# A change to a kernel

A Trainium2 kernel in raw Bass. Each change is traced through the code before it is run; then its result is given, and at the end why.

## The inputs

From the reference program:

~~~python
kernel_name = 'mk_sandwich_d1_jaxref_r4_e4b3e1'
~~~

The reference program's inputs, by name, type and shape:

~~~text
L0_attn_x: float32 [8, 512, 256]
L0_attn_W_qkv: float32 [768, 256]
L0_attn_W_o: float32 [256, 256]
L0_attn_W_LTM: float32 [16, 16, 16]
L0_attn_V_gs: float32 [16]
L0_attn_V_T0: float32 [16]
L0_attn_beta_tau: float32 [16]
L0_attn_beta_gm: float32 [16]
L0_attn_C_ch: float32 [16]
L0_attn_gamma: float32 [16]
L0_attn_alpha_ppd: float32 [1]
L0_attn_IC_threshold: float32 [1]
L0_ffn_W_fc: float32 [1024, 256]
L0_ffn_W_proj: float32 [256, 1024]
~~~

## The kernel

This version passes the check below. Parts that the changes do not touch are left out, as marked.

~~~python
from contextlib import ExitStack
import numpy as np
import concourse.bass as bass
from concourse import mybir
F32 = mybir.dt.float32
F32R = mybir.dt.float32r
BF16 = mybir.dt.bfloat16
ALU = mybir.AluOpType
ACT = mybir.ActivationFunctionType
AX = mybir.AxisListType
B, L, D, H, DK, F = 8, 512, 256, 16, 16, 1024
P = 128
# ... lines 13 to 25 left out
STEPS, BETA, THRESHOLD = 5, 0.9, 1.0
# ... lines 27 to 48 left out
def build(nc, x, w_qkv, w_o, w_fc, w_proj, w_ltm, head_params, shared_params, ident, head_mask, pick, out):
    ctx = ExitStack()
    with ctx:
# ... lines 52 to 72 left out
        gvt = sb("gvt", [P, HALVES])
        rch = sb("rch", [P, HALVES])
        ret = sb("ret", [P, HALVES * DK])
        coef = sb("coef", [P, HALVES * DK])
        wblk = sb("wblk", [P, HALVES, DK, HH])
        summer = sb("summer", [P, HALVES, 4, GRP, 4 * HH])
        eps_sb = sb("eps_sb", [P, 3])
        ksum = sb("ksum", [P, KT, H])
        stats = [sb(f"stats{i}", [P, TILES, 6]) for i in range(4)]
        moments = [sb(f"moments{i}", [P, TILES, 2]) for i in range(4)]
        dev = [sb(f"dev{i}", [P, TILES]) for i in range(4)]
        rdev = [sb(f"rdev{i}", [P, TILES]) for i in range(4)]
        nmr = sb("nmr", [P, TILES])
        squares = {n: sb(f"squares{n}", [P, TILES]) for n in (1, 2, 3, 4)}
        spread = {n: sb(f"spread{n}", [P, TILES]) for n in (1, 4)}
        twice_mean = sb("twice_mean", [P, TILES])
        eight = sb("eight", [P, TILES])
        tail_nmr = sb("tail_nmr", [P, TILES])
        passed = sb("passed", [P, TILES, D])
        total = {n: sb(f"total{n}", [P, TILES]) for n in (1, 4)}
        minus_mean = {4: sb("minus_mean4", [P, TILES])}
        minus_mean_x = [sb(f"minus_mean_x{i}", [P, TILES]) for i in range(3)]
        minus_half = sb("minus_half", [P, TILES])
        xa = sb("xa", [P, TILES, D])
        xf = sb("xf", [P, KT, L])
        xt = sb("xt", [P, 2, KT, L], F32R)
        kc = sb("kc", [P, L])
        ksq = sb("ksq", [P, L])
        kdev = sb("kdev", [P, TILES * HH])
        krd = sb("krd", [P, TILES * HH])
        krx = sb("krx", [P, TILES, DK, HH])
        kf = sb("kf", [P, L])
        qf = sb("qf", [P, HALVES, L])
        vf = sb("vf", [P, HALVES, L])
        vrep = sb("vrep", [P, NV, L])
        v_rows = nc.dram_tensor("v_rows", (2 * HALVES, P, L), F32, kind="Internal").ap()
        state = sb("state", [P, NS, 2, L])
        prod = sb("prod", [P, NZ, 2, L])
        yt = sb("yt", [P, HALVES, L])
        oo = sb("oo", [P, TILES, D])
        x1 = [sb(f"x1_{i}", [P, TILES, D]) for i in range(2)]
        x1f = sb("x1f", [P, KT, L])
        x1t = sb("x1t", [P, 2, KT, L], F32R)
        hr = sb("hr", [P, 2, L])
        ht = sb("ht", [P, FT, L])
        yf = sb("yf", [P, TILES, D])
        spk = sb("spk", [P, TILES, D])
        sign = sb("sign", [P, 2, STEPS, 2, D], BF16)
        drive_sb = sb("drive_sb", [P, STEPS])
        ident_b = sb("ident_b", [P, P], BF16)
        wfc_raw = ht[:, :, :].rearrange("p f l -> p (f l)")[:, 0:KT * F].rearrange("p (t n) -> p t n", t=KT)
        wqkv_raw = state[:, :, :, :].rearrange("p z i l -> p (z i l)")[:, 0:KT * 3 * D].rearrange(
            "p (t n) -> p t n", t=KT)
        p_u = [ps(f"p_u{i}", [P, L]) for i in range(NU)]
        p_k = ps("p_k", [P, L])
        p_y = ps("p_y", [P, L])
        p_a = ps("p_a", [P, L])
        p_c = [ps(f"p_c{i}", [P, L]) for i in range(2)]
        S = {name: sem(name) for name in """
            x_in wv_in wkq_in params_in tables_in weights_in again_in out_done
            setup_ready setup_exp wv_high wv_low wk_high wk_low wq_high wq_low wide_high wide_low
            halves_set ones_ready wv_mean wv_centred wkq_mean wkq_centred wide_mean wide_copied wide_centred wo_mean wo_centred tables_done setup_step
            n1_stats n1_sum n1_mean n1_var n1_dev n1_step n1_done  xt_turned xt_done xt_high xt_low
            k_proj k_sq k_var k_dev k_rdev k_spread k_scale k_done k_bank  v_proj v_done  q_proj q_done
            v_out hebb_done state_done prod_done sum_done y_done
            o_proj o_done n2_var n2_dev n2_step n2_done x1_done
            n3_var n3_dev n3_step n3_done  x1_turned x1t_done x1t_high x1t_low
            up_done relu_done h_done down_done yf_done
            sign_done count_done spk_done n4_stats n4_mean n4_var n4_dev n4_step n4_offset n4_done pool_step res_done
            tail_out tail_x1 tail_var2 tail_dev2 tail_var3 tail_dev3 tail_n3 tail_turned tail_high tail_low tail_up tail_relu tail_h
            tail_down tail_prod tail_var4 tail_dev4 tail_offset tail_norm4 tail_sum tail_res tail_step""".split()}
        v_in = [sem(f"v_in{i}") for i in range(NV)]
        def at(value):
            return max(value, 0) if isinstance(value, int) else value
        def run(iteration):
            iteration(0, True, False, False, True)
            iteration(1, True, True, False, True)
            iteration(2, True, True, True, True)
            for g in range(3, B - 1):
                iteration(g, True, True, True, True)
            iteration(B - 1, True, True, True, False)
        def tokens(u):
            return slice(u * P, (u + 1) * P)
        def heads_inside(a):
            return a.rearrange("(h e) n -> e h n", e=DK)
        def heads_first(w):
            return w.rearrange("p (c h e) -> p c h e", h=HH, e=DK)
        def heads_last(w):
            return w.rearrange("p (c e h) -> p c h e", h=HH, e=DK)
        def by_tile(a, b):
            return a[b * L:(b + 1) * L, :].rearrange("(u p) d -> p u d", p=P)
        LAST = B - 1
        def pair_cols(pair):
            return slice(2 * pair * P, 2 * (pair + 1) * P)
        def part(bank, i):
            return bank[:, i * D:(i + 1) * D]
        turn_bank = [p_a, p_y]
        TAIL_SET = {2: 1, 3: 2, 4: 1}
        up_bank = [p_u[2], p_k, p_u[0], p_u[1]]
        down_bank = [p_a, p_y, p_u[2], p_k]
        PASSES = ((0, 0), (0, 1), (1, 0))
        block = ctx.enter_context(nc.Block())
        @block.sync
        def _(sp):
            w_rows = w_qkv.rearrange("(t p) n -> p t n", p=P)
            sp.dma_start(xa[:, :, :], by_tile(x, 0)).then_inc(S["x_in"], 16)
            sp.dma_start(ident_sb[:, :], ident).then_inc(S["tables_in"], 16)
            sp.dma_start(wqkv_raw[:, :, 2 * D:3 * D], w_rows[:, :, 2 * D:3 * D]).then_inc(S["wv_in"], 16)
            sp.dma_start(wqkv_raw[:, :, 0:2 * D], w_rows[:, :, 0:2 * D]).then_inc(S["wkq_in"], 16)
            sp.dma_start(wfc_raw, w_fc.rearrange("(t p) n -> p t n", p=P)).then_inc(S["weights_in"], 16)
            sp.dma_start(wo_sb[:, :, :], w_o.rearrange("(t p) n -> p t n", p=P)).then_inc(S["weights_in"], 16)
            sp.dma_start(wproj_sb[:, :, :], w_proj.rearrange("(t p) n -> p t n", p=P)).then_inc(S["weights_in"], 16)
            def load_x(b):
                sp.wait_ge(S["xt_turned"], at(KT * b))
                sp.dma_start(xa[:, :, :], by_tile(x, b)).then_inc(S["x_in"], 16)
            def store_v(b, half):
                sp.wait_ge(S["v_done"], at(2 * b + half + 1))
                sp.dma_start(v_rows[(2 * b + half) % 4], vf[:, half, :]).then_inc(S["v_out"], 16)
            def spread_v(b, s):
                half, features = step_features(s)
                if s % HS == 0:
                    sp.wait_ge(S["v_out"], 16 * (2 * b + half + 1))
                for i, d in enumerate(features):
                    n = 2 * (SLOTS * b + s) + i
                    sp.wait_ge(S["hebb_done"], at(n - NV + 1))
                    rows = v_rows[(2 * b + half) % 4, d * HH:(d + 1) * HH, :]
                    sp.dma_start(vrep[:, n % NV, :], rows.unsqueeze(0).broadcast_to([DK, HH, L])).then_inc(
                        v_in[n % NV], 16)
            def store_out(b):
                sp.wait_ge(S["res_done"], at(b + 1))
                sp.dma_start(by_tile(out, b), x1[b % 2][:, :, :]).then_inc(S["out_done"], 16)
            def load_again(b):
                sp.wait_ge(S["out_done"], at(16 * (b - 1)))
                sp.dma_start(x1[b % 2][:, :, :], by_tile(x, b)).then_inc(S["again_in"], 16)
            load_x(1)
            store_v(0, 0)
            for g in range(B):
                for s in range(SLOTS):
                    spread_v(g, s)
                    if s == 4: store_v(g, 1)
                    if s == 2 and g >= 3: store_out(g - 3)
                    if s == 5 and g >= 1: load_again(g - 1)
                    if s == 6 and g == LAST:
                        sp.wait_ge(S["xt_turned"], KT * B)
                        sp.dma_start(xa[:, :, :], by_tile(x, LAST)).then_inc(S["again_in"], 16)
                    if s == 13 and g < B - 1: store_v(g + 1, 0)
                    if s == 12 and g < B - 2: load_x(g + 2)
            store_out(B - 3)
            store_out(B - 2)
            for u in range(TILES):
                if u < TILES - 1:
                    sp.wait_ge(S["tail_sum"], u + 1)
                else:
                    sp.wait_ge(S["tail_res"], 1)
                row = LAST * L + u * P
                sp.dma_start(out[row:row + P, :], xa[:, u, :]).then_inc(S["out_done"], 16)
            sp.wait_ge(S["out_done"], 16 * (LAST + TILES))
        @block.tensor
        def _(pe):
            def turn_x(b, t):
                pe.wait_ge(S["k_done"], at(2 * b))
                pe.wait_ge(S["xt_done"], at(KT * b + t))
                pe.wait_ge(S["n1_done"], at(TILES * (b + 1)))
                for u in range(TILES):
                    last = pe.transpose(p_a[:, tokens(u)], xa[:, u, t * P:(t + 1) * P], ident_sb[:, :])
                last.then_inc(S["xt_turned"], 1)
            def project(b, first_col, done, bank=p_a):
                for t in range(KT):
                    for i, j in PASSES:
                        last = pe.matmul(bank[:, :], wqkv_s[:, i, t, first_col:first_col + P], xt[:, j, t, :],
                                         start=(t == i == j == 0), stop=(t == KT - 1 and i == 1))
                last.then_inc(S[done], 1)
            def project_v(b, half):
                pe.wait_ge(S["xt_low"], at(KT * (b + 1)))
                pe.wait_ge(S["k_done"], at(2 * b + half))
                if half == 0: pe.wait_ge(S["x1t_done"], at(KT * (b - 1) - 1))
                project(b, 2 * D + half * P, "v_proj")
            def project_k(b, half):
                pe.wait_ge(S["v_done"], at(2 * b + half + 1))
                project(b, D + half * P, "k_proj")
            def project_q(b, half):
                pe.wait_ge(S["k_dev"], at(2 * b + half + 1))
                project(b, half * P, "q_proj")
            def key_variance(b, half):
                pe.wait_ge(S["k_sq"], at(2 * b + half + 1))
                for u in range(TILES):
                    last = pe.matmul(p_a[:, u * HH:(u + 1) * HH], ksq[:, u * P:(u + 1) * P], mean_sb[:, :],
                                     start=True, stop=True)
                last.then_inc(S["k_var"], 1)
            def key_scale(b, half):
                pe.wait_ge(S["k_spread"], at(2 * b + half + 1))
                if b > 0 or half > 0: pe.wait_ge(S["q_done"], 2 * b + half + 1)
                for u in range(TILES):
                    scale = krx[:, u, :, :].rearrange("p e h -> p (e h)")
                    last = pe.transpose(p_a[:, tokens(u)], scale, ident_sb[:, :])
                last.then_inc(S["k_scale"], 1)
            def sums(b, m):
                half, dl = m // 4, m % 4
                if dl == 0:
                    pe.wait_ge(S["y_done"], at(2 * b + half))
                    pe.wait_ge(S["q_done"], at(2 * b + half + 1))
                    pe.matmul(p_y[:, :], wblk[:, half, :, :].rearrange("p d h -> p (d h)"), qf[:, half, :],
                              start=True, stop=False, skip_group_check=True)
                if b == LAST and m == HS - 1:
                    pe.wait_ge(S["prod_done"], SLOTS * B - 1)
# ... lines 278 to 310 left out
            def turn_x1(b, t):
                pe.wait_ge(S["n3_done"], at(TILES * (b + 1)))
                pe.wait_ge(S["k_done"], min(2 * (b + 2), 2 * B))
                pe.wait_ge(S["xt_done"], min(KT * (b + 3), KT * B))
# ... lines 315 to 362 left out
            pe.wait_ge(S["wv_in"], 16)
            column_means(p_u[0][:, 0:D], wqkv_raw[:, :, 2 * D:3 * D], "wv_mean")
            pe.wait_ge(S["wkq_in"], 16)
            column_means(p_u[1][:, 0:2 * D], wqkv_raw[:, :, 0:2 * D], "wkq_mean")
            pe.wait_ge(S["tables_in"], 32)
# ... lines 368 to 378 left out
            def iteration(g, now, before, two_before, after):
                b, b1, b2 = g + 1, g - 1, g - 2
                for s in range(SLOTS):
                    if g == 0 and s == 1:
                        pe.wait_ge(S["weights_in"], 48)
# ... lines 384 to 392 left out
                    if before and s in (0, 1): sums(b1, 6 + s)
                    if now and s >= 4 and s % 2 == 0: sums(g, (s - 4) // 2)
                    if now:
                        if s == 0: project_v(g, 1)
                        if s == 1: project_k(g, 1)
                        if s == 1 and two_before: up(b2, 7)
                        if s == 2: key_variance(g, 1)
                    if before and s == 2:
# ... lines 401 to 405 left out
                    if two_before and 3 <= s < 7: down(b2, s - 3, before)
# ... lines 407 to 412 left out
                    if two_before and s == 8: count_spikes(b2, 0)
                    if two_before and after and s == 10: count_spikes(b2, 1)
                    if before and s == 9:
                        turn_x1(b1, 0)
                        turn_x1(b1, 1)
                    if after and not before and s == 11: key_variance(b, 0)
                    if after and not before and s == 13: key_scale(b, 0)
                    if before and after:
# ... lines 421 to 440 left out
            def tail_out(pair):
                pe.wait_ge(S["y_done"], 2 * B)
# ... lines 443 to 483 left out
        def _(act):
            act.dma_start(wt[:, :], heads_inside(w_ltm)).then_inc(S["params_in"], 16)
            act.dma_start(hp[:, :, :].rearrange("p n t -> p (n t)"),
                          heads_inside(head_params.rearrange("p n t -> p (n t)"))).then_inc(S["params_in"], 16)
            act.dma_start(shp[:, :], shared_params).then_inc(S["params_in"], 16)
            act.dma_start(mask_sb[:, :], heads_inside(head_mask)).then_inc(S["tables_in"], 16)
            act.wait_ge(S["setup_ready"], 1)
            nc.scalar.activation(zt[:, :], absv[:, :], ACT.Exp, scale=-1.0).then_inc(S["setup_exp"], 1)
            def deviation(n, b):
                act.wait_ge(S[f"n{n}_var"], at(b + 1))
                eps = eps_sb[:, 0:1] if n < 4 else eps_sb[:, 2:3] if b == LAST - 1 else eps_sb[:, 1:2]
                nc.scalar.activation(dev[n - 1][:, :], squares[n][:, :], ACT.Sqrt, bias=eps, scale=1.0 / D).then_inc(
                    S[f"n{n}_dev"], 1)
            def total_x(b):
                act.wait_ge(S["x_in"], 16 * (b + 1))
                for u in range(TILES):
                    last = nc.scalar.activation(passed[:, u, :], xa[:, u, :], ACT.Identity, accum_out=total[1][:, u:u + 1])
# ... lines 501 to 504 left out
            def squares_x(b):
                act.wait_ge(S["n1_mean"], b + 1)
                for u in range(TILES):
                    last = nc.scalar.activation(passed[:, u, :], xa[:, u, :], ACT.Square, bias=minus_mean_x[b % 3][:, u:u + 1],
# ... lines 509 to 524 left out
            def norm1(b):
                norm(1, b, xa, xa, "x_in", 16 * (b + 1))
# ... lines 527 to 566 left out
            def squares_x1(b):
                act.wait_ge(S["n1_mean"], b + 1)
                act.wait_ge(S["x1_done"], b + 1)
                for u in range(TILES):
                    last = nc.scalar.activation(passed[:, u, :], x1[b % 2][:, u, :], ACT.Square,
                                                bias=minus_mean_x[b % 3][:, u:u + 1], accum_out=squares[3][:, u:u + 1])
                last.then_inc(S["n3_var"], 1)
# ... lines 574 to 589 left out
            def signs(b, pair, first=0, count=STEPS):
                act.wait_ge(S["yf_done"], at(TILES * b + 2 * (pair + 1)))
                act.wait_ge(S["count_done"], at(2 * (b - 1) + pair + 1))
                for j in range(first, first + count):
                    last = nc.scalar.activation(sign[:, pair, j, :, :], yf[:, 2 * pair:2 * pair + 2, :], ACT.Sign,
                                                bias=drive_sb[:, j:j + 1], scale=BELOW_ONE)
                if first + count == STEPS: last.then_inc(S["sign_done"], 1)
# ... lines 597 to 628 left out
                S["n1_mean"], 1)
            norm1(0)
            act.wait_ge(S["wv_centred"], 1)
            nc.scalar.copy(wqkv_s[:, 0, :, 2 * D:3 * D], wqkv_raw[:, :, 2 * D:3 * D]).then_inc(S["wv_high"], 1)
            copy_xt(0, 0)
            copy_xt(0, 1)
            act.wait_ge(S["wkq_centred"], 1)
            for t in range(KT):
                last = nc.scalar.copy(heads_last(wqkv_s[:, 0, t, D:2 * D]), heads_first(wqkv_raw[:, t, D:2 * D]))
            last.then_inc(S["wk_high"], 1)
            for t in range(KT):
                last = nc.scalar.copy(heads_last(wqkv_s[:, 0, t, 0:D]), heads_first(wqkv_raw[:, t, 0:D]))
            last.then_inc(S["wq_high"], 1)
            copy(p_c[0][:, :], vf[:, 0, :], "v_proj", 1, "v_done")
            square_k(0, 0)
            key_deviation(0, 0)
            spread_k(0, 0)
            act.wait_ge(S["setup_ready"], 2)
            nc.scalar.activation(ret[:, :], goc[:, :], ACT.Exp, scale=-1.0)
            nc.scalar.activation(signm[:, :], marg[:, :], ACT.Tanh).then_inc(S["setup_exp"], 1)
            copy(p_c[1][:, :], qf[:, 0, :], "q_proj", 1, "q_done")
            def iteration(g, now, before, two_before, after):
                b, b1, b2 = g + 1, g - 1, g - 2
                for s in range(SLOTS):
                    if g == 0 and s in (3, 4):
                        copy(p_c[s - 3][:, :], hr[:, s - 3, :], "wide_mean", s - 2, "wide_copied")
                    if g == 0 and s == 9:
                        act.wait_ge(S["wide_centred"], 2)
                        nc.scalar.copy(wfc_s[:, 0, :, :], wfc_raw).then_inc(S["wide_high"], 1)
                    if g == 0 and s == 15: centre_out()
                    if s == 0:
                        if after: total_x(b)
                        if now: copy_v(g, 1)
                        if two_before: hidden(b2, 6)
                    if s == 1:
                        if now: square_k(g, 1)
                        if two_before: hidden(b2, 7)
                    if s == 2:
                        if before: copy_y(b1, 1)
                        if now: key_deviation(g, 1)
                        if after:
                            squares_x(b)
                            deviation(1, b)
                    if s == 3:
                        if before:
                            copy_o(b1, 0)
                            copy_o(b1, 1)
                        if now: copy_q(g, 1)
                        if before:
                            squares_o(b1)
                            deviation(2, b1)
                    if s == 4:
                        if now: spread_k(g, 1)
                        if after: norm1(b)
                        if two_before: copy_yf(b2, 0)
                    if s == 5:
# ... lines 685 to 699 stand in the diff
                        if before: norm(3, b1, x1[b1 % 2], oo, "x1_done", b1 + 1)
                    if s == 9:
                        if two_before and after: total_count(b2, 0)
                        if two_before and not after: copy_count(b2, 0)
                        if before:
                            copy_x1t(b1, 0)
                            copy_x1t(b1, 1)
                        if two_before and after: signs(b2, 1, 0, 2)
                        if two_before and not after: signs(b2, 1)
                    if s == 10:
                        if after: copy_v(b, 0)
                        if two_before and after: signs(b2, 1, 2, 3)
                        if after: square_k(b, 0)
                        if two_before and after:
                            squares_count(b2, 0)
                            total_count(b2, 1)
                            squares_count(b2, 1)
                        if not after:
                            hidden(b1, 0)
                            hidden(b1, 1)
                    if s == 11:
                        if now: copy_y(g, 0)
                        if two_before and after: deviation(4, b2)
                        if after: key_deviation(b, 0)
                        if before and after:
                            hidden(b1, 0)
                            hidden(b1, 1)
                        if before: hidden(b1, 2)
                        if not after: hidden(b1, 3)
                    if s == 12 and not after:
                        hidden(b1, 4)
                        hidden(b1, 5)
                    if s == 13:
                        if after:
                            copy_q(b, 0)
                            spread_k(b, 0)
                        if before and after:
                            hidden(b1, 3)
                            hidden(b1, 4)
                        if not after:
                            hidden(b1, 6)
                            hidden(b1, 7)
                            copy_count_last()
                    if s == 14 and two_before and after: norm4(b2)
                    if before and after and s == 15: hidden(b1, 5)
                    if not after:
                        if s == 15: copy_yf(b1, 0)
            run(iteration)
            def tail_deviation(n, first, count, number):
                act.wait_ge(S[f"tail_var{n}"], number)
                tiles = slice(first, first + count)
                eps = eps_sb[:, 2:3] if n == 4 else eps_sb[:, 0:1]
                k = TAIL_SET[n]
                nc.scalar.activation(dev[k][:, tiles], moments[k][:, tiles, 1], ACT.Sqrt, bias=eps).then_inc(
                    S[f"tail_dev{n}"], 1)
            def tail_norm4(u):
# ... lines 756 to 768 left out
            deviation(4, LAST - 2)
# ... lines 770 to 781 left out
            deviation(4, LAST - 1)
# ... lines 783 to 787 left out
        def _(dve):
# ... lines 789 to 806 left out
            def scales(n, b):
                dve.wait_ge(S[f"n{n}_dev"], at(b + 1))
                dve.wait_ge(S[f"n{n}_done"], at(TILES * b))
                v.reciprocal(rdev[n - 1][:, :], dev[n - 1][:, :]).then_inc(S[f"n{n}_step"], 1)
            def mean_out():
                dve.wait_ge(S["weights_in"], 48)
# ... lines 813 to 852 left out
            dve.wait_ge(S["params_in"], 48)
# ... lines 854 to 860 left out
            statistics(1, 0, xa, "x_in", 16)
            moments_of(1, 0)
            scales(1, 0)
# ... lines 864 to 873 left out
            dve.wait_ge(S["tables_in"], 32)
            dve.wait_ge(S["wkq_in"], 16)
# ... lines 876 to 889 left out
            def low_weights(first_col, high, low):
                cols = slice(first_col, first_col + D)
                dve.wait_ge(S[high], 1)
                for t in range(KT):
                    last = v.tensor_tensor(heads_last(wqkv_s[:, 1, t, cols]), heads_first(wqkv_raw[:, t, cols]),
                                           heads_last(wqkv_s[:, 0, t, cols]).bitcast(F32), ALU.subtract)
                last.then_inc(S[low], 1)
            def series(*terms):
                for n in terms:
                    step(v.scalar_tensor_tensor(t2[:, :], t2[:, :], 1.0 / n, t1[:, :], ALU.add, ALU.mult))
            series(13, 11)
            low_weights(D, "wk_high", "wk_low")
            series(9)
            low_weights(0, "wq_high", "wq_low")
            series(7, 5, 3)
            step(v.scalar_tensor_tensor(t2[:, :], t2[:, :], 1.0, t0[:, :], ALU.add, ALU.mult))
            step(v.tensor_scalar(t2[:, :], t2[:, :], 2.0, None, ALU.mult))
            step(v.scalar_tensor_tensor(sp_v[:, :], vn[:, :], 0.0, t2[:, :], ALU.max, ALU.add))
            step(v.reciprocal(rch[:, :], hp[:, 4, :]))
            for half in range(HALVES):
                hs = slice(half * DK, (half + 1) * DK)
                step(v.tensor_scalar(t0[:, hs], sp_v[:, hs], hp[:, 2, half:half + 1], None, ALU.mult))
                v.tensor_scalar(goc[:, hs], t0[:, hs], rch[:, half:half + 1], None, ALU.mult)
                last = v.tensor_scalar(marg[:, hs], t0[:, hs], shp[:, 1:2], shp[:, 0:1], ALU.subtract, ALU.mult)
            last.then_inc(S["setup_ready"], 1)
            key_reciprocal(0, 0)
            step(v.tensor_scalar(t1[:, :], zt[:, :], 1.0, None, ALU.add))
            step(v.reciprocal(t1[:, :], t1[:, :]))
            step(v.scalar_tensor_tensor(t2[:, :], vn[:, :], 0.0, zt[:, :], ALU.is_ge, ALU.max))
            step(v.tensor_tensor(t1[:, :], t1[:, :], t2[:, :], ALU.mult))
            norm_k(0, 0)
            dve.wait_ge(S["setup_exp"], 2)
            def tables():
                for half in range(HALVES):
                    hs = slice(half * DK, (half + 1) * DK)
                    step(v.scalar_tensor_tensor(t0[:, hs], sp_v[:, hs], hp[:, 3, half:half + 1], t1[:, hs], ALU.mult,
                                                ALU.mult))
                for half in range(HALVES):
                    hs = slice(half * DK, (half + 1) * DK)
                    step(v.scalar_tensor_tensor(coef[:, hs], signm[:, hs], hp[:, 5, half:half + 1], t0[:, hs], ALU.mult,
                                                ALU.mult))
                mask = mask_sb[:, :].unsqueeze(1)
                for half in range(HALVES):
                    hs = slice(half * DK, (half + 1) * DK)
                    v.tensor_tensor(wblk[:, half, :, :], mask.broadcast_to([P, DK, HH]),
                                    wt[:, hs].unsqueeze(2).broadcast_to([P, DK, HH]), ALU.mult)
                    for dl in range(4):
                        by_group = coef[:, hs].rearrange("p (g l) -> p g l", g=GRP)[:, :, dl]
                        last = v.tensor_tensor(summer[:, half, dl, :, dl * HH:(dl + 1) * HH],
                                               mask.broadcast_to([P, GRP, HH]),
                                               by_group.unsqueeze(2).broadcast_to([P, GRP, HH]), ALU.mult)
                last.then_inc(S["tables_done"], 1)
            def iteration(g, now, before, two_before, after):
                b, b1, b2 = g + 1, g - 1, g - 2
                for s in range(SLOTS):
                    first = s % HS == 0
# ... lines 946 to 961 stand in the diff
                    if after and s == 15: norm_k(b, 0)
            run(iteration)
            tail_steps = [0]
            def tail_step(ins):
                tail_steps[0] += 1
                ins.then_inc(S["tail_step"], 1)
                dve.wait_ge(S["tail_step"], tail_steps[0])
            def tail_moments(n, first, count, srcs):
                k = TAIL_SET[n]
                for u, src in zip(range(first, first + count), srcs):
                    last = v.bn_stats(stats[k][:, u, :], src)
                tail_step(last)
                for u in range(first, first + count):
                    last = v.bn_aggr(moments[k][:, u, :], stats[k][:, u, :])
                last.then_inc(S[f"tail_var{n}"], 1)
            def tail_reciprocal(n, first, count, number):
                dve.wait_ge(S[f"tail_dev{n}"], number)
                tiles = slice(first, first + count)
                k = TAIL_SET[n]
                tail_step(v.reciprocal(rdev[k][:, tiles], dev[k][:, tiles]))
            def tail_attention_moments(pair):
                dve.wait_ge(S["tail_out"], pair + 1)
                dve.wait_ge(S["n2_var"], LAST)
                tail_moments(2, 2 * pair, 2, [part(p_u[pair], i) for i in range(2)])
            def tail_attention(pair):
                dve.wait_ge(S["n2_done"], TILES * LAST)
                tail_reciprocal(2, 2 * pair, 2, pair + 1)
                dve.wait_ge(S["again_in"], 16 * B)
                for i in range(2):
                    u = 2 * pair + i
                    last = v.scalar_tensor_tensor(xa[:, u, :], part(p_u[pair], i), rdev[1][:, u:u + 1],
                                                  xa[:, u, :], ALU.mult, ALU.add)
                last.then_inc(S["tail_x1"], 1)
                dve.wait_ge(S["tail_x1"], pair + 1)
                dve.wait_ge(S["n3_var"], LAST)
                tail_moments(3, 2 * pair, 2, [xa[:, 2 * pair + i, :] for i in range(2)])
            def tail_norm3(pair):
                dve.wait_ge(S["n3_done"], TILES * LAST)
                tail_reciprocal(3, 2 * pair, 2, pair + 1)
                dve.wait_ge(S["x1_turned"], KT * LAST)
                for u in (2 * pair, 2 * pair + 1):
                    last = v.tensor_scalar(oo[:, u, :], xa[:, u, :], rdev[2][:, u:u + 1], None, ALU.mult)
                last.then_inc(S["tail_n3"], 1)
            def tail_low(pair):
                dve.wait_ge(S["tail_high"], pair + 1)
                dve.wait_ge(S["up_done"], FT * LAST)
                v.tensor_tensor(x1t[:, 1, :, pair_cols(pair)],
                                turn_bank[pair][:, :].rearrange("p (t l) -> p t l", t=KT),
                                x1t[:, 0, :, pair_cols(pair)].bitcast(F32), ALU.subtract).then_inc(S["tail_low"], 1)
            def tail_square(n):
                dve.wait_ge(S["tail_relu"], n + 1)
                dve.wait_ge(S["down_done"], TILES * LAST)
                v.tensor_tensor(ht[:, n, :], up_bank[n % 4][:, :], hr[:, n % 2, :], ALU.mult).then_inc(S["tail_h"], 1)
            def last_read():
                dve.wait_ge(S["state_done"], 2 * SLOTS * B)
                dve.wait_ge(S["sum_done"], HS * LAST + HS - 2)
                dve.wait_ge(S["q_done"], 2 * B)
                s = SLOTS - 1
                v.tensor_tensor(prod[:, s % NZ, :, :], state[:, s % NS, :, :],
                                qf[:, s // HS, :].unsqueeze(1).broadcast_to([P, 2, L]), ALU.mult).then_inc(
                    S["tail_prod"], 1)
            def count_rest(pair, j):
                tiles = slice(2 * pair, 2 * pair + 2)
                if j == 0:
                    dve.wait_ge(S["yf_done"], TILES * (LAST - 1) + 2 * (pair + 1))
                    dve.wait_ge(S["res_done"], LAST - 1)
                    tail_step(v.tensor_scalar(spk[:, tiles, :], yf[:, tiles, :], DRIVES[0], None, ALU.is_gt))
                    return
                last = v.scalar_tensor_tensor(spk[:, tiles, :], yf[:, tiles, :], DRIVES[j], spk[:, tiles, :], ALU.is_gt,
                                              ALU.add)
                if j < STEPS - 1:
                    tail_step(last)
                else:
                    last.then_inc(S["spk_done"], 1)
            def tail_count(u):
                dve.wait_ge(S["tail_down"], u + 1)
                drive = down_bank[u][:, 0:D]
                tail_step(v.tensor_scalar(yf[:, u, :], drive, DRIVES[0], None, ALU.is_gt))
                for j in range(1, STEPS):
                    tail_step(v.scalar_tensor_tensor(yf[:, u, :], drive, DRIVES[j], yf[:, u, :], ALU.is_gt, ALU.add))
            def tail_spikes(u):
                tail_moments(4, u, 1, [yf[:, u, :]])
                tail_reciprocal(4, u, 1, u + 1)
                mean, scale = moments[1][:, u, 0:1], rdev[1][:, u:u + 1]
                if u < TILES - 1:
                    v.scalar_tensor_tensor(tail_nmr[:, u:u + 1], mean, -1.0, scale, ALU.mult, ALU.mult).then_inc(
                        S["tail_offset"], 1)
                else:
                    tail_step(v.tensor_scalar(yf[:, u, :], yf[:, u, :], mean, scale, ALU.subtract, ALU.mult))
                    v.tensor_tensor(xa[:, u, :], xa[:, u, :], yf[:, u, :], ALU.add).then_inc(S["tail_res"], 1)
# ... lines 1052 to 1054 left out
            scales(4, LAST - 2)
# ... lines 1056 to 1070 left out
            scales(4, LAST - 1)
# ... lines 1072 to 1076 left out
        def _(pool):
# ... lines 1078 to 1086 left out
            def add_attention(b):
                pool.wait_ge(S["n2_done"], at(TILES * (b + 1)))
                pool.wait_ge(S["again_in"], at(16 * (b + 1)))
                p.tensor_tensor(x1[b % 2][:, :, :], x1[b % 2][:, :, :], oo[:, :, :], ALU.add).then_inc(S["x1_done"], 1)
            def add_feed_forward(b):
                pool.wait_ge(S["n4_done"], at(TILES * (b + 1)))
                p.tensor_tensor(x1[b % 2][:, :, :], x1[b % 2][:, :, :], spk[:, :, :], ALU.add).then_inc(S["res_done"], 1)
            def rest(value, high, low, ready, count, done):
                pool.wait_ge(S[ready], at(count))
                p.tensor_tensor(low, value, high.bitcast(F32), ALU.subtract).then_inc(S[done], 1)
            def low_x(b, t):
                rest(xf[:, t, :], xt[:, 0, t, :], xt[:, 1, t, :], "xt_high", KT * b + t + 1, "xt_low")
            def low_x1(b, t):
                rest(x1f[:, t, :], x1t[:, 0, t, :], x1t[:, 1, t, :], "x1t_high", KT * b + t + 1, "x1t_low")
            rest(wqkv_raw[:, :, 2 * D:3 * D], wqkv_s[:, 0, :, 2 * D:3 * D], wqkv_s[:, 1, :, 2 * D:3 * D], "wv_high", 1,
                 "wv_low")
            steps = [0]
            def step(ins):
                steps[0] += 1
                ins.then_inc(S["pool_step"], 1)
                pool.wait_ge(S["pool_step"], steps[0])
            def moments_of(n, b):
                pool.wait_ge(S["n4_stats"], b - LAST + 3)
                pool.wait_ge(S[f"n{n}_dev"], at(b))
                means = [stats[n - 1][:, :, i] for i in (1, 4)]
                sums = [stats[n - 1][:, :, i] for i in (2, 5)]
                if n == 4:
                    p.tensor_tensor(twice_mean[:, :], means[0], means[1], ALU.add)
                p.tensor_tensor(squares[n][:, :], sums[0], sums[1], ALU.add)
                step(p.tensor_tensor(spread[n][:, :], means[0], means[1], ALU.subtract))
                step(p.tensor_tensor(spread[n][:, :], spread[n][:, :], eight[:, :], ALU.mult))
                step(p.tensor_tensor(spread[n][:, :], spread[n][:, :], spread[n][:, :], ALU.mult))
                p.tensor_tensor(squares[n][:, :], squares[n][:, :], spread[n][:, :], ALU.add).then_inc(S[f"n{n}_var"], 1)
            def spike_offsets(b):
                pool.wait_ge(S["n4_step"], at(b + 1))
                pool.wait_ge(S["n4_done"], at(TILES * b))
                if b < LAST - 2:
                    p.tensor_tensor(nmr[:, :], minus_mean[4][:, :], rdev[3][:, :], ALU.mult).then_inc(S["n4_offset"], 1)
                    return
                step(p.tensor_tensor(twice_mean[:, :], twice_mean[:, :], minus_half[:, :], ALU.mult))
                p.tensor_tensor(nmr[:, :], twice_mean[:, :], rdev[3][:, :], ALU.mult).then_inc(S["n4_offset"], 1)
            pool.wait_ge(S["halves_set"], 1)
            low_x(0, 0)
            low_x(0, 1)
            def centre_wide(part):
                cols = slice(part * L, (part + 1) * L)
                pool.wait_ge(S["wide_copied"], part + 1)
                p.tensor_tensor(wfc_raw[:, :, cols], wfc_raw[:, :, cols],
                                hr[:, part, :].unsqueeze(1).broadcast_to([P, KT, L]), ALU.subtract).then_inc(
                    S["wide_centred"], 1)
            def low_wide(t, part):
                cols = slice(part * L, (part + 1) * L)
                rest(wfc_raw[:, t, cols], wfc_s[:, 0, t, cols], wfc_s[:, 1, t, cols], "wide_high", 1, "wide_low")
            def iteration(g, now, before, two_before, after):
                b, b1, b2 = g + 1, g - 1, g - 2
                for s in range(SLOTS):
                    if two_before and after and s == 14: spike_offsets(b2)
                    if not after and s == 9:
                        low_x1(b1, 0)
                        low_x1(b1, 1)
                    if s > 0 and now: read(g, s - 1)
# ... lines 1148 to 1154 stand in the diff
                        low_x1(b1, 1)
                    if two_before and after and s == 15: add_feed_forward(b2)
            run(iteration)
            for b in (LAST - 2, LAST - 1):
                moments_of(4, b)
                spike_offsets(b)
                add_feed_forward(b)
            for u in range(TILES - 1):
                pool.wait_ge(S["tail_norm4"], u + 1)
                p.tensor_tensor(xa[:, u, :], xa[:, u, :], yf[:, u, :], ALU.add).then_inc(S["tail_sum"], 1)
def constants():
    ident = np.eye(P, dtype=np.float32)
    head_of = np.arange(P) // DK
    head_mask = (head_of[:, None] == np.arange(HH)[None, :]).astype(np.float32)
    pick = np.zeros((P, DK, P), np.float32)
    for d in range(DK):
        pick[d * HH + head_of, d, np.arange(P)] = 1.0
    return ident, head_mask, pick
def kernel(**inputs):
    import concourse.bacc as _bacc
    from concourse import mybir as _mybir
    from concourse.bass_utils import run_bass_kernel_spmd as _run
    a = {k: np.asarray(v) for k, v in inputs.items()}
    def by_value_feature(w):
        return w.reshape(HALVES, HH, DK, -1).transpose(0, 2, 1, 3).reshape(D, -1)
    w_qkv = a["L0_attn_W_qkv"]
    w_qkv = np.concatenate([w_qkv[:2 * D], by_value_feature(w_qkv[2 * D:])]).T
    w_o = by_value_feature(a["L0_attn_W_o"].T)
    w_ltm = a["L0_attn_W_LTM"].reshape(HALVES, HH, DK, DK).transpose(1, 3, 0, 2).reshape(P, HALVES * DK)
    names = ["V_gs", "V_T0", "beta_tau", "beta_gm", "C_ch", "gamma"]
    by_head = np.stack([a["L0_attn_" + n].reshape(HALVES, HH).T for n in names], 1)
    head_params = np.repeat(by_head, DK, 0)
    shared = np.broadcast_to(np.concatenate([a["L0_attn_alpha_ppd"], a["L0_attn_IC_threshold"]])[None], (P, 2))
    ident, head_mask, pick = constants()
    given = {
        "x": a["L0_attn_x"].reshape(B * L, D), "w_qkv": w_qkv, "w_o": w_o, "w_fc": a["L0_ffn_W_fc"].T,
        "w_proj": a["L0_ffn_W_proj"].T, "w_ltm": w_ltm, "head_params": head_params, "shared_params": shared,
        "ident": ident, "head_mask": head_mask, "pick": pick,
    }
    nc = _bacc.Bacc("TRN2", target_bir_lowering=False, num_devices=1)
    arrays, args = {}, []
    for name, value in given.items():
        value = np.ascontiguousarray(value)
        arrays[f"in_{name}"] = value
        args.append(nc.dram_tensor(f"in_{name}", value.shape, _mybir.dt.from_np(value.dtype),
                                   kind="ExternalInput").ap())
    out = nc.dram_tensor("out", (B * L, D), _mybir.dt.float32, kind="ExternalOutput").ap()
    build(nc, *args, out)
    r = _run(nc, [arrays], core_ids=[0])
    return r.results[0]["out"].reshape(B, L, D)
~~~

## The check

Each version is built for the chip and then run in the instruction-level simulator with its race detector on. The run must end, and the outputs must be finite and agree with the reference within bounds. A version can fail by a data race, a semaphore race, a deadlock, NaN or inf, wrong values, a read of memory that it has not written, or a refusal by the build. The simulator fills memory that was never written with NaN and refuses most reads of bytes that still belong to an earlier tile.

## Change 1, to the kernel above

~~~diff
--- before.py
+++ after.py
@@ -685,15 +685,16 @@
                         if before: norm(2, b1, oo, oo, "x1_done", b1)
                         if two_before:
                             copy_yf(b2, 1)
-                            signs(b2, 0)
+                            signs(b2, 0, 0, 1)
                     if s == 6:
+                        if before:
+                            squares_x1(b1)
+                            deviation(3, b1)
                         if two_before: copy_yf(b2, 2)
                     if s == 7:
                         if now: copy_key(g)
-                        if before:
-                            squares_x1(b1)
-                            deviation(3, b1)
                         if after: copy_xt(b, 0)
+                        if two_before: signs(b2, 0, 1, 4)
                     if s == 8:
                         if after: copy_xt(b, 1)
                         if two_before: copy_yf(b2, 3)
@@ -946,16 +947,16 @@
                     if now and not first: hebbian(g, s, 0)
                     if s > 0 and now: scan(g, s - 1, 1)
                     if s == 0 and before: scan(b1, SLOTS - 1, 1)
-                    if before and s == 8: scales(3, b1)
                     if now:
                         if first: hebbian(g, s, 0)
                         hebbian(g, s, 1)
                         scan(g, s, 0)
                     if g == 0 and s == 1: tables()
-                    if after and s == 3: scales(1, b)
                     if now and s == 4: key_reciprocal(g, 1)
+                    if after and s == 4: scales(1, b)
                     if before and s == 5: scales(2, b1)
                     if now and s == 6: norm_k(g, 1)
+                    if before and s == 8: scales(3, b1)
                     if two_before and after and s == 13: scales(4, b2)
                     if g == 0 and s == 13: mean_out()
                     if after and s == 13: key_reciprocal(b, 0)
@@ -1148,7 +1149,7 @@
                     if g == 0 and s in (5, 6): centre_wide(s - 5)
                     if g == 0 and 10 <= s < 14: low_wide((s - 10) // 2, s % 2)
                     if s == 0 and before: read(b1, SLOTS - 1)
-                    if before and s == 6: add_attention(b1)
+                    if before and s == 5: add_attention(b1)
                     if after and s in (7, 9): low_x(b, (s - 7) // 2)
                     if before and after and s == 10:
                         low_x1(b1, 0)
~~~

### Trace

1. The hunks in order.
   - ACT, s=5: `signs(b2, 0)` becomes `signs(b2, 0, 0, 1)`. It touches `sign`, `yf` and `sign_done`.
   - ACT, s=6: `squares_x1(b1)` and `deviation(3, b1)` move here from s=7. They touch `passed`, `squares[3]`, `dev[2]`, `n3_var` and `n3_dev`.
   - ACT, s=7: `signs(b2, 0, 1, 4)` is added after `copy_xt(b, 0)`.
   - DVE: `scales(3, b1)` stays in s=8 but goes behind that slot's hebbian and scan calls. `scales(1, b)` moves from s=3 to s=4, behind `key_reciprocal(g, 1)`. They touch `rdev[2]`, `rdev[0]`, `n3_step` and `n1_step`.
   - Pool: `add_attention(b1)` moves from s=6 to s=5. It touches `x1`, `oo` and `x1_done`.

2. Does the split of signs keep its count? The first call runs j=0, where 0+1 is not 5, so nothing is incremented. The second runs j=1..4, and 1+4=5 equals STEPS, giving one `sign_done`. Each batch therefore still has five planes and one increment. Both calls wait for `count_done` ≥ 2(b2-1)+1, clamped at 0: b2=0 gives 0, b2=3 gives 5, b2=5 gives 11. Plane 0 is written under the same guard as before.

3. Can the final increment cover plane 0? Both calls are on ScalarE, whose queue the Trainium skill calls strict FIFO ("PSUM — Partial Sum Buffer"). The kernel already splits pair 1 the same way, with `signs(b2, 1, 0, 2)` and `(1, 2, 3)`. Between the halves of pair 0, `copy_yf(b2, 2)` fills another tile of `yf`; pair 0 reads tiles 0 and 1. Plane 0 is complete when the signal fires.

4. Can PE's `count_spikes(b2, 0)` at s=8 be starved? The later signs sit behind `copy_xt(b, 0)`, which needs `turn_x(b, 0)`. That waits for `k_done` ≥ 2b, supplied by DVE `norm_k(g, 1)` at s=6, and for `n1_done`, supplied by ACT at s=4. The slot in which PE calls `turn_x` is left out. Nothing printed puts it behind the counting.

5. Pool: `add_attention(b1)` waits for `n2_done` ≥ 4(b1+1) and `again_in` ≥ 16(b1+1). For g=1 these are 4 and 16; for g=4, 16 and 64; for g=7, 28 and 112. ACT supplies the first from `norm(2, b1, ...)` at s=5, which needs DVE `scales(2, b1)` at s=5. Ahead of that stand `hebbian(g, 5, ...)`, `scan(g, 4, 1)` and `scan(g, 5, 0)`; these can need only older Pool reads. `read(g, 4)` comes before the add in Pool's slot 5. SP issues `load_again(g - 1)` at s=5 after `spread_v(g, 5)`, whose `hebb_done` bound is for earlier features. The wait closes without Pool's slot-5 read.

6. Does the earlier `squares_x1` block `copy_key` in a cycle? Its `x1_done` ≥ b1+1 comes from Pool's slot 5. `copy_key(g)` now sits behind it and feeds the second half's keys, used from DVE s=8. Step 5's chain stays within slots up to 5. PE may meet `down(b2, 3)` at s=6 needing an output copy, but `sums(g, 1)` precedes it, so products from slots 2 and 3 are drained. The down waits are left out. No cycle appears.

7. DVE s=4: `key_reciprocal` runs first, which lets ACT's `spread_k(g, 1)` go; then `scales(1, b)` lets `norm1(b)` go. Its `n1_dev` ≥ b+1 comes from ACT s=2. In that order both sides meet. ACT's norm(3) at s=8 waits for a `scales(3, b1)` whose `n3_dev` came at ACT s=6; the preceding hebbians need `copy_key`, at ACT s=7.

8. Did a moved wait protect a neighbour? `scales(3, b1)` before `hebbian(g, 8, 0)` formerly also implied that ACT had finished `copy_key(g)`. At g=0 `before` is false, and the same hebbian ran without that wait, so its own left-out wait must suffice. `scales(1, b)` at s=3 is likewise absent at g=7, where `after` is false, although slots 3 and 4 run.

9. Data hazards. `squares_x1` reads `x1[b1 % 2]` after `x1_done`. `passed` and `squares[3]` are ACT-only in the loop, and `deviation` waits for `n3_var`. `dev[2]` from b1-1 was read before `n3_step`, which norm(3) of the previous iteration consumed. `oo` is next written by norm(3), under `x1_done` ≥ b1+1. `rdev[0]` and `rdev[2]` keep their `n1_done` and `n3_done` waits. No operand changes shape or memory.

10. Weighing: the riskiest change is the earlier `add_attention`, which both Pool and ACT now wait upon; `pool.wait_ge(S["n2_done"], at(TILES * (b + 1)))` with DVE's slot-5 `scales(2, b1)` closes it. What remains is a cycle through the left-out PE slots. The forecast is a pass.

Verdict before the run: it passes the check (chance of passing: 86 in 100).

### Result

The version failed with a semaphore race.

~~~text
SemaphoreRace: Pool (I-6838) waits for semaphore $106 again_in >= 112, which can be met by SP (I-615) (incremented it to 112) and also by SP (I-621) (incremented it to 128): on hardware the wait may pass after either.
~~~

## Trying a fix

Pool's wait for `again_in` >= 112 is `add_attention(6)` at g=7: 16*(6+1). The increment to 112 is SP's `load_again(6)`, slot 5. The one to 128 is SP's reload of `xa` in slot 6, which waits only for `xt_turned` >= 16, reached in iteration 6, and for `hebb_done` in `spread_v(7, 6)`. Neither follows Pool's wait, which stands behind `n2_done` and so DVE's slot-5 `scales(2, 6)`, nor the landing of the first load. Moving `add_attention` to slot 5 set the report off. From `load_again(2)` on, the earlier loads are ordered by `out_done` through `res_done`. The reload needs a counter whose earlier waits precede it. `x_in` qualifies: its 128 is consumed before `xt_turned` reaches 16. Waiting for `x1_done` on SP would also do, but holds back later spreads.

~~~diff
--- before.py
+++ after.py
@@ -215,5 +215,5 @@
                     if s == 6 and g == LAST:
                         sp.wait_ge(S["xt_turned"], KT * B)
-                        sp.dma_start(xa[:, :, :], by_tile(x, LAST)).then_inc(S["again_in"], 16)
+                        sp.dma_start(xa[:, :, :], by_tile(x, LAST)).then_inc(S["x_in"], 16)
                     if s == 13 and g < B - 1: store_v(g + 1, 0)
                     if s == 12 and g < B - 2: load_x(g + 2)
@@ -988,5 +988,5 @@
                 dve.wait_ge(S["n2_done"], TILES * LAST)
                 tail_reciprocal(2, 2 * pair, 2, pair + 1)
-                dve.wait_ge(S["again_in"], 16 * B)
+                dve.wait_ge(S["x_in"], 16 * (B + 1))
                 for i in range(2):
                     u = 2 * pair + i
~~~

`again_in` now ends at 112, so Pool's last wait has one possible supplier. `x_in` gets 16 from the first load and 16 from each of seven more, 128, and the reload makes 144, which DVE awaits before reading `xa`. The reload still follows `xt_turned` >= 16, hence ACT's `x_in` waits. The risks are a left-out wait for `again_in` >= 128, which would deadlock, and another fault hidden behind this race. A pass is likely. Chance of passing: 81 in 100.

The patched version passed the check.

The run confirms that moving the `xa` reload to `x_in` removes the reported race, and no second fault shows; the patched version was not run on a chip. The patch cures the fault and adds no wait. It takes back no part of the change. No run shows that the move of `add_attention` alone set the report off. The value of `NV`, which sets the bound on `hebb_done`, and the slot of `turn_x` are in left-out lines, so that neither wait of the reload gives the missing order rests on the report. The feared left-out wait for `again_in` ≥ 128 did not show as a deadlock.

## Why change 1 failed

An increment that a wait for at least a count did not count is safe when it is ordered after that wait or after the increments that the wait counted; here the one to 128 is ordered after neither. The Trainium skill's DMA page says that two DMAs in flight on one semaphore can fill each other's count. With 10 increments from one and 6 from the other, a chip could add attention to stale rows of `x1[0]`. Which order kept the old placement clean is not visible in the printed lines.

The trace in hindsight. Step 5 went wrong. It computed "for g=7, 28 and 112" and then asked only whether the increments would arrive: "The wait closes without Pool's slot-5 read." It named `load_again` as the source and passed over the second producer at `if s == 6 and g == LAST:`. The DVE tail's `16 * B` = 128 shows that the semaphore exceeds 112. That was enough to suspect the pair before the run, although the old placement had passed.

Step 9 checked memory accesses but not which increments could meet each wait. Step 10 named the right call, yet closed it with `n2_done` and `scales(2, b1)`, neither of which orders the two `again_in` loads. The patched version separates them. The iteration arithmetic in step 5 was correct. Step 2 has a slip without effect on the result: its bound 2(b2-1)+1 gives 9 for b2=5, not 11.

To carry over. When a change moves a wait for at least a count, list every instruction that increments that semaphore, including last-iteration special cases. Check that each increment that the wait does not count is ordered after the wait, or after the increments that the wait counts.
